# A change to a kernel

A Trainium2 kernel in raw Bass. Each change is traced through the code before it is run; then its result is given, and at the end why.

## The inputs

From the reference program:

~~~python
kernel_name = 'mk_gnn_resnorm_d4_gnn_r64_2d95d7'
~~~

The reference program's inputs, by name, type and shape:

~~~text
x: float32 [100000, 128]
src: int32 [50000]
dst: int32 [50000]
edge_attr_18: float32 [50000, 18]
edge_attr_54: float32 [50000, 54]
edge_weight: float32 [50000]
L0_gnn_W: float32 [256, 128]
L0_gnn_b: float32 [128]
L1_gnn_lin_W: float32 [128, 128]
L1_gnn_lin_b: float32 [128]
L1_gnn_f1_W1: float32 [64, 54]
L1_gnn_f1_W2: float32 [128, 64]
L1_gnn_f2_W1: float32 [64, 18]
L1_gnn_f2_W2: float32 [128, 64]
L1_gnn_conv1_rel_W: float32 [128, 128]
L1_gnn_conv1_rel_b: float32 [128]
L1_gnn_conv1_root_W: float32 [128, 128]
L1_gnn_conv2_rel_W: float32 [128, 128]
L1_gnn_conv2_rel_b: float32 [128]
L1_gnn_conv2_root_W: float32 [128, 128]
L1_gnn_lin1_W: float32 [128, 128]
L1_gnn_lin1_b: float32 [128]
L1_gnn_lin2_W: float32 [128, 128]
L1_gnn_lin2_b: float32 [128]
L1_gnn_cat_W: float32 [128, 256]
L1_gnn_cat_b: float32 [128]
L1_gnn_norm_w: float32 [128]
L1_gnn_norm_b: float32 [128]
L1_gnn_norm_ms: float32 [128]
L1_gnn_lins_W: float32 [3, 128, 128]
L1_gnn_lins_b: float32 [3, 128]
L1_gnn_final_W: float32 [128, 128]
L1_gnn_final_b: float32 [128]
L2_gnn_W: float32 [128, 128]
L2_gnn_b: float32 [128]
L3_gnn_W: float32 [128, 128]
L3_gnn_b: float32 [128]
L3_gnn_gamma: float32 [128]
L3_gnn_beta: float32 [128]
~~~

## The kernel

This version passes the check below. Parts that the changes do not touch are left out, as marked.

~~~python
import concourse.bass as bass
from concourse import mybir
from contextlib import ExitStack
F32 = mybir.dt.float32
BF16 = mybir.dt.bfloat16
I32 = mybir.dt.int32
ALU = mybir.AluOpType
ACT = mybir.ActivationFunctionType
P = 128
H = 128
G = 4
BLK = G * P
# ... lines 13 to 21 left out
DMA = 16
# ... lines 23 to 28 left out
    def sem(name):
        held.append(nc.alloc_semaphore(name=f"{phase}_{name}"))
        return held[-1]
    ctx.callback(clear)
    return sem
class Turn:
    def __init__(self, q, slot, unroll):
        self.q, self.slot, self.unroll = q, slot, unroll
    @property
    def b(self):
        return self.q * self.unroll + self.slot
    @property
    def fixed(self):
        return isinstance(self.q, int)
    def of(self, ring):
        return self.slot % ring
    def round(self, ring):
        return self.q * (self.unroll // ring) + self.slot // ring
    def back(self, lag):
        k = self.slot - lag
        return Turn(self.q + k // self.unroll, k % self.unroll, self.unroll)
    def pair(self):
        return Turn(self.q, self.slot // 2, self.unroll // 2)
    def twice(self, i):
        return Turn(self.q, 2 * self.slot + i, 2 * self.unroll)
    def live(self, n):
        return not self.fixed or 0 <= self.b < n
    def past(self, n):
        return not self.fixed or self.b >= n
# ... lines 58 to 65 left out
def after(eng, sem, count, most=None):
    if isinstance(count, int):
        count = count if most is None else min(count, most)
        if count <= 0:
            return
    eng.wait_ge(sem, count)
def landed(ring, i, parts=1):
    turns = i // ring if isinstance(i, int) else i.round(ring)
    return (turns + 1) * (DMA * parts)
def live(i, n):
    return 0 <= i < n
# ... lines 77 to 82 left out
def load_row_pair(sp, rows, table, m, sem):
    sp.dma_start(rows.rearrange("p h c -> p (h c)"),
                 table[:, 2 * m * BLK:2 * (m + 1) * BLK].broadcast_to([P, 2 * BLK])).then_inc(sem, DMA)
def turn_squares(nc, out, rows):
    return nc.vector.transpose(out, rows.rearrange("p j (c k) -> p c j k", c=4))
def store_squares(sp, table, turned, sem):
    sp.dma_start(table, turned).then_inc(sem, DMA)
def load_squares(sp, turned, table, sem):
# ... lines 91 to 96 stand in the diff
    return bank[:, :, :].rearrange("p j f -> p (j f)")
def to4(row):
    return row[:, :].unsqueeze(1).broadcast_to([P, G, H])
def per_row(v):
    return v.unsqueeze(2).broadcast_to([P, G, H])
def gather(nc, rows, table, idx, sem):
    for j in range(G):
        nc.gpsimd.indirect_dma_start(out=rows[:, j, :], out_offset=None, in_=table,
                                     in_offset=bass.IndirectOffsetOnAxis(ap=idx[:, j:j + 1], axis=0)).then_inc(sem, DMA)
def scatter(nc, table, idx, rows, sem):
    for j in range(G):
        nc.gpsimd.indirect_dma_start(out=table, out_offset=bass.IndirectOffsetOnAxis(ap=idx[:, j:j + 1], axis=0),
                                     in_=rows[:, j, :], in_offset=None, bounds_check=table.shape[0] - 1,
                                     oob_is_err=False).then_inc(sem, DMA)
COUNT, MEAN_OF, SQUARES = range(3)
PARTS = 7
# ... lines 113 to 131 left out
def transpose4(nc, bank, rows, ident):
    for j in range(G):
        i = nc.tensor.transpose(bank[:, j, :], rows[:, j, :], ident[:, :])
    return i
def split_row(nc, s, row3, part, rest, then):
    then(nc.vector.tensor_copy(part[:, :], rest[:, 0, :]))
    then(nc.vector.tensor_tensor(rest[:, 1, :], rest[:, 0, :], part[:, :], ALU.subtract))
    then(nc.vector.tensor_scalar(row3, part[:, :], s["ident"][0:3, 0:1], None, ALU.mult))
    then(nc.vector.tensor_copy(part[:, :], rest[:, 1, :]))
    then(nc.vector.tensor_tensor(rest[:, 0, :], rest[:, 1, :], part[:, :], ALU.subtract))
    then(nc.vector.scalar_tensor_tensor(row3, part[:, :], s["ident"][0:3, 1:2], row3, ALU.mult, ALU.add))
    then(nc.vector.scalar_tensor_tensor(row3, rest[:, 0, :], s["ident"][0:3, 2:3], row3, ALU.mult, ALU.add))
def build(nc, a, out, n_nodes):
    NB = a["x"].shape[0] // BLK
    EB = a["dst_rows"].shape[0] // BLK
# ... lines 147 to 150 left out
    NROWS, EROWS = NB * BLK, EB * BLK
    def dram(name, shape, dt=F32):
        return nc.dram_tensor(name, shape, dt, kind="Internal").ap()
    tab = dict(
# ... lines 155 to 157 left out
        home=dram("home", (NROWS, 1), I32), home_mask=dram("home_mask", (1, NROWS), BF16),
        cont=dram("cont_row", (1, EROWS), BF16), pen=dram("pen_row", (1, EROWS), BF16),
        ends=dram("ends_row", (1, EROWS), BF16), cnt=dram("cnt_row", (1, EROWS)), sdeg=dram("sdeg_rows9", (9, EROWS), BF16))
    with ExitStack() as top:
        def sb(name, shape, dt=F32):
            return top.enter_context(nc.sbuf_tensor(name, shape, dt))
        s = dict(
            src=sb("src_cols", [P, EB * G], I32), dst=sb("dst_cols", [P, EB * G], I32),
            scat=sb("scatter_cols", [P, EB * G], I32), at=sb("edge_row_cols", [P, EB * G], I32),
            home=sb("home_cols", [P, EB * G], I32), node=sb("node_cols", [P, NB, G], I32),
            ew=sb("edge_weight_cols", [P, EB * G]),
            ident=sb("ident", [P, P]), eps=sb("eps", [P, 2]), ones=sb("ones", [1, P]), half=sb("minus_half", [P, 32]),
            w0=sb("w0", [P, 2, H]), wsum=sb("w0_sum", [P, H]), wneg=sb("w0_neg", [P, H]), b0=sb("b0_row", [P, H]),
            lin=sb("lin", [P, H]), A1=sb("A1", [P, H]), R1=sb("R1", [P, H]), A2=sb("A2", [P, H]), R2=sb("R2", [P, H]),
# ... lines 172 to 181 left out
        ring = dict(rows=sb("ring_rows", [P, 8, G, H]), own=sb("ring_own", [P, 8, G, H]), cont=sb("ring_cont", [P, 8, BLK], BF16),
                    home=sb("ring_home", [P, 2, NB // 2, G], I32))
        def arriving(phase, **rings):
            return {m: [nc.alloc_semaphore(name=f"{phase}_{m}{i}") for i in range(n)] for m, n in rings.items()}
        to_edges1 = arriving("edges1", homes_in=4, rows_in=4, own_in=4, cont_in=2, ea_in=4, home_in=2, hT_saved=2)
        h_saved = arriving("edges1", h_saved=4)["h_saved"]
        to_edges2 = arriving("edges2", rows_in=8, own_in=8, cont_in=8)
        with ExitStack() as early:
            def eb(name, shape, dt=F32):
                return early.enter_context(nc.sbuf_tensor(name, shape, dt))
            first = dict(
                x=eb("p_x", [P, 4, G, H]), xs=eb("p_xs", [P, 2, G, H]), xd=eb("p_xd", [P, 2, G, H]),
# ... lines 194 to 207 left out
def setup(nc, a, tab, s, first, arrivals, ring, EB, NB):
    with ExitStack() as ctx:
        def sb(name, shape, dt=F32):
            return ctx.enter_context(nc.sbuf_tensor(name, shape, dt))
        sem = phase_semaphores(nc, ctx, "setup")
        W = EB * G
        NROWS, EROWS = NB * BLK, EB * BLK
# ... lines 215 to 255 left out
        loads = [(s["w0"][:, :, :], a["L0_gnn_W"].rearrange("(s k) o -> k s o", s=2)),
                 (s["lin"][:, :], a["lin_T"]), (s["cat"][:, :, :], a["cat_T"].rearrange("(s k) o -> k s o", s=2)),
# ... lines 258 to 274 left out
        def _(sp):
# ... lines 276 to 291 left out
            sp.dma_start(tab["home"].rearrange("(p r) o -> p (r o)", p=P), rownum[:, :]).then_inc(home_stored, DMA)
# ... lines 293 to 323 left out
        def _(pool):
            nc.gpsimd.memset(f2w1[:, :], 0.0).then_inc(pads_cleared, 1)
            nc.gpsimd.memset(s["ident"][:, :], 0.0).then_inc(consts, 1)
# ... lines 327 to 331 left out
            nc.gpsimd.affine_select(out=s["ident"][:, :], in_=s["ident"][:, :], compare_op=ALU.not_equal, fill=1.0,
# ... lines 333 to 335 left out
            nc.gpsimd.iota(s["node"][:, :, :].rearrange("p (b h) j -> p b (h j)", h=2), pattern=[[2 * BLK, NB // 2], [1, 2 * G]], base=0, channel_multiplier=2 * G)
            nc.gpsimd.memset(s["half"][:, :], -0.5)
# ... lines 338 to 340 left out
            gather(nc, first["xs"][:, 0], a["x"], s["src"][:, 0:G], arrivals["xs_in"][0])
            gather(nc, first["xd"][:, 0], a["x"], s["dst"][:, 0:G], arrivals["xd_in"][0])
        @block.tensor
        def _(pe):
            pe.wait_ge(masks, 5)
            pe.wait_ge(consts, 6)
            nc.tensor.matmul(ps_k[:, 0, :], pre[:, W - 1:W], s["ident"][:, :], start=True, stop=True)
            nc.tensor.matmul(ps_k[:, 1, :], cntA[:, W - 1:W], s["ident"][:, :], start=True, stop=True).then_inc(linked, 1)
# ... lines 349 to 362 left out
            for c in range(4):
                i = nc.tensor.transpose(ps_d[:, c, :], cnt_t[:, c, :], s["ident"][0:KC, 0:KC])
            i.then_inc(cnt_turned, 1)
        @block.vector
        def _(dve):
# ... lines 368 to 371 left out
            nc.vector.tensor_tensor(cont[:, :], dst_r[:, :], prv_r[:, :], ALU.is_equal).then_inc(masks, 1)
# ... lines 373 to 392 left out
            nc.vector.tensor_tensor(same[:, :], s["dst"][:, :], nxt[:, :], ALU.is_equal).then_inc(masks, 1)
# ... lines 394 to 420 left out
def nodes01(nc, a, tab, s, first, arrivals, ring, to_edges1, NB, EB):
    with ExitStack() as ctx:
        def sb(name, shape, dt=F32):
            return ctx.enter_context(nc.sbuf_tensor(name, shape, dt))
        def ps(name):
            return ctx.enter_context(nc.psum_tensor(name, [P, G, P], F32))
        sem = phase_semaphores(nc, ctx, "nodes01", sum(arrivals.values(), []))
        def col(c):
            return s["cols"][:, c:c + 1]
        x, xs, xd, pen = first["x"], first["xs"], first["xd"], first["pen"]
        v, o = sb("p_v", [P, 4, G, H]), sb("p_o", [P, 4, G, H])
        xT, x1T, xx = sb("p_xT", [P, 2, BLK]), sb("p_x1T", [P, 2, BLK]), sb("p_xx", [P, 4, BLK])
# ... lines 433 to 441 left out
        bank_t, bank_o, bank_l, bank_u, bank_h, bank_r, bank_s, bank_e = (ps(f"p_ps{i}") for i in range(8))
# ... lines 443 to 526 left out
        def _(pool):
# ... lines 528 to 539 left out
            def rows_spaced(rows, idx, sem):
# ... lines 541 to 571 left out
                    nc.gpsimd.tensor_tensor(rs[:, q.of(2), lo:hi], guard[:, q.of(2), lo:hi], s["half"][:, lo:hi],
                                            ALU.pow).then_inc(rooted, 1)
# ... lines 574 to 585 left out
        def _(pe):
# ... lines 587 to 594 left out
            def step(t):
                e = t.pair().back(1)
                even = t.slot % 2 == 0
                if t.live(NB):
                    pe.wait_ge(x_in[t.pair().of(2)], landed(2, t.pair()))
                    bank_t_left(t)
                    transpose4(nc, bank_t, x[:, t.of(4)], s["ident"]).then_inc(x_turned, 1)
# ... lines 602 to 615 left out
                if t.live(NB):
                    pe.wait_ge(x_copied, t.b + 1)
                    after(pe, biased, t.b)
                    for j in range(G):
                        i = nc.tensor.matmul(bank_o[:, j, :], xT[:, t.of(2), tile(j)], s["w0"][:, 0, :],
# ... lines 621 to 628 left out
                if n.live(NB):
# ... lines 630 to 634 left out
                    transpose4(nc, bank_t, o[:, n.of(4)], s["ident"]).then_inc(x1_turned, 1)
                if even and e.live(EB):
                    pe.wait_ge(xs_in[e.of(2)], landed(2, e, G))
                    after(pe, scanned, e.b)
                    transpose4(nc, bank_s, xs[:, e.of(2)], s["ident"]).then_inc(s_turned, 1)
# ... lines 640 to 656 left out
                if even and e.live(EB):
                    pe.wait_ge(xd_in[e.of(2)], landed(2, e, G))
# ... lines 659 to 664 left out
                    transpose4(nc, bank_t, xd[:, e.of(2)], s["ident"]).then_inc(xd_turned, 1)
# ... lines 666 to 671 left out
                if n.live(NB):
                    pe.wait_ge(x1_copied, n.b + 1)
                    after(pe, h1_ready, n.b)
                    nc.tensor.matmul(flat(bank_l), s["lin"][:, :], x1T[:, n.of(2), :],
# ... lines 676 to 678 left out
        def _(act):
# ... lines 680 to 683 left out
            def step(t):
                even = t.slot % 2 == 0
                if t.live(NB):
                    act.wait_ge(x_turned, t.b + 1)
                    after(act, product, t.b - 1)
                    nc.scalar.activation(xT[:, t.of(2), :], flat(bank_t), ACT.Copy).then_inc(x_copied, 1)
# ... lines 690 to 693 left out
                if n.live(NB):
                    act.wait_ge(u_done1, n.b + 1)
                    after(act, cat_done, n.b - 1)
                    nc.scalar.activation(h1[:, n.of(2), :], flat(bank_l), ACT.Silu, bias=col(B1)).then_inc(h1_ready, 1)
# ... lines 698 to 703 left out
                if n.live(NB):
                    act.wait_ge(x1_turned, n.b + 1)
                    after(act, lined, n.b - 1)
                    nc.scalar.activation(x1T[:, n.of(2), :], flat(bank_t), ACT.Copy).then_inc(x1_copied, 1)
                n = t.back(2)
                if n.live(NB):
                    q, c = n.pair(), n.slot % 2 * G
                    act.wait_ge(scaled, q.b + 1)
                    if n.past(4):
                        act.wait_ge(saved[q.of(2)], landed(2, q.back(2)))
# ... lines 714 to 716 left out
                e = t.pair().back(1)
                if even and e.live(EB):
                    act.wait_ge(xd_turned, e.b + 1)
                    after(act, e_product, e.b - 1)
                    nc.scalar.activation(xdT[:, e.of(2), :], flat(bank_t), ACT.Copy).then_inc(xd_copied, 1)
                q = t.pair().back(1)
                e = q.back(1)
                if even == (t.fixed and t.b >= NB) and e.live(EB):
                    act.wait_ge(scaled, q.b + 1)
                    if e.past(2):
                        act.wait_ge(e_saved[e.of(2)], landed(2, e.back(2)))
# ... lines 728 to 734 left out
                if n.live(NB):
                    act.wait_ge(lined, n.b + 1)
                    after(act, r0_ready, n.b - 3)
                    nc.scalar.activation(xx[:, n.of(4), :], flat(bank_l), ACT.Silu, bias=col(LIN_B)).then_inc(active, 1)
            staggered(act, FIRST, NB, STEPS, UNROLL, step)
        @block.vector
        def _(dve):
            def residual(i, n):
# ... lines 743 to 746 left out
                elif n.past(4):
                    dve.wait_ge(h_saved[n.pair().of(2)], landed(2, n.pair().back(2)))
                nc.vector.tensor_tensor(hs[i + 1][:, n.of(4 if i == 2 else 2), :], act_out[i][:, :], hs[i][:, n.of(2), :],
                                        ALU.add).then_inc(r_added[i], 1)
            def step(t):
                even = t.slot % 2 == 0
                e = t.pair().back(1)
# ... lines 754 to 759 left out
                n, q = t, t.pair()
                if n.live(NB):
                    c = n.slot % 2 * G
# ... lines 763 to 766 left out
                    dve.wait_ge(x_in[q.of(2)], landed(2, q))
                    nc.vector.scalar_tensor_tensor(v[:, n.of(4)], v[:, n.of(4)], 0.0, x[:, n.of(4)],
                                                   ALU.max, ALU.add).then_inc(summed, 1)
                q = t.pair().back(1)
# ... lines 771 to 777 left out
                n, q = t, t.pair()
                if n.live(NB):
                    c = n.slot % 2 * G
# ... lines 781 to 786 left out
                n = t.pair().back(3)
                if even and n.live(EB):
                    dve.wait_ge(e_applied, n.b + 1)
                    if n.past(2):
                        dve.wait_ge(squares_saved[n.of(2)], landed(2, n.back(2)))
                    turn_squares(nc, oeT[:, n.of(2), :], oe[:, n.of(2)]).then_inc(e_squared, 1)
                if even and e.live(EB):
                    dve.wait_ge(s_turned, e.b + 1)
                    dve.wait_ge(pen_in[e.of(2)], landed(2, e))
                    after(dve, scanned, e.b)
                    after(dve, e_product, e.b - 1)
                    nc.vector.tensor_tensor_scan(run[:, e.of(2), :], pen[:, e.of(2), :], flat(bank_s),
                                                 initial=run[:, 1 - e.of(2), BLK - 1:BLK] if e.past(1) else 0.0,
# ... lines 800 to 805 left out
                if n.live(NB):
# ... lines 807 to 809 left out
                    nc.vector.scalar_tensor_tensor(hs[0][:, n.of(2), :], flat(bank_h), col(CAT_B), xx[:, n.of(4), :],
                                                   ALU.add, ALU.add).then_inc(r0_ready, 1)
                q = t.pair()
                if not even and e.live(EB):
                    dve.wait_ge(e_biased, e.b + 1)
                    dve.wait_ge(xd_in[e.of(2)], landed(2, e, G))
# ... lines 816 to 859 left out
            def step_and_more(t):
                step(t)
                if t.fixed and t.b == LATE:
                    bias_rows(s["b2x3"], s["b2"]).then_inc(b2_split, 1)
                if t.fixed and t.b == LATE + 2:
                    bias_rows(s["b3x3"], s["b3"])
                if t.fixed and t.b == LATE + 4:
                    default_row()
                if t.fixed and t.b == LATE + 6:
                    degrees()
                if t.fixed and t.b == LATE + 8:
# ... lines 871 to 874 left out
def edges1(nc, a, tab, s, ring, to_edges1, h_saved, NB, EB, LAST):
    with ExitStack() as ctx:
        def sb(name, shape, dt=F32):
            return ctx.enter_context(nc.sbuf_tensor(name, shape, dt))
        def ps(name):
            return ctx.enter_context(nc.psum_tensor(name, [P, G, P], F32))
        sem = phase_semaphores(nc, ctx, "edges1", sum(to_edges1.values(), []))
        def col(c):
            return s["cols"][:, c:c + 1]
# ... lines 884 to 890 stand in the diff
        hs = [sb(f"q_r{i}", [P, 2, BLK]) for i in range(3)] + [ring["own"][:, 4:8].rearrange("p r j f -> p r (j f)")]
        act_out = [sb(f"q_s{i}", [P, BLK]) for i in range(3)]
        last = sb("q_last", [P, BLK])
        hn, hm = sb("q_hn", [P, 4, BLK]), sb("q_hm", [P, 2, BLK])
        nmask = sb("q_nmask", [P, 4, BLK], BF16)
        NC = 2
        CB = NB // NC
        home, at_home = ring["home"], sb("q_at_home", [P, NB, G])
# ... lines 899 to 901 left out
        bank_t, bank_l, bank_f1, bank_f2, bank_u1, bank_u2, bank_h, bank_r = (ps(f"q_ps{i}") for i in range(8))
        homes_in, rows_in, own_in, cont_in, ea_in, home_in, hT_saved = (
# ... lines 904 to 909 stand in the diff
             "scanned2", "u_done1", "u_done2", "h1_ready", "h2_ready", "cat_done", "r0_ready", "masked", "e_counted",
             "n_masked", "n_counted"))
        compared, bounded, mask_stored = sem("compared"), sem("bounded"), sem("mask_stored")
        shared, gathered, added = sem("shared"), sem("gathered"), sem("added")
        r_done, r_act, r_added = ([sem(f"{m}{i}") for i in range(3)] for m in ("r_done", "r_act", "r_added"))
        MASK_AT, DENSE_AT, DENSE_LAG = 5, 8, 1
        STEPS = EB + 3
        UNROLL, FIRST, LOOP_TO = 4, 16, EB // 4 * 4
        def dense(t):
            behind = DENSE_AT - DENSE_LAG
# ... lines 920 to 928 stand in the diff
        def _(sp):
            home_v = tab["home"].rearrange("(b p h) o -> p b (h o)", p=P, h=2 * G)
            for c in range(NC):
                sp.dma_start(home[:, c].rearrange("p (b h) j -> p b (h j)", h=2),
                             home_v[:, c * NB // 4:(c + 1) * NB // 4, :]).then_inc(home_in[c], DMA)
            for t in range(EB + 10):
                if t == DENSE_AT:
# ... lines 936 to 942 stand in the diff
                for m in (m.b for m in dense(Turn(t // UNROLL, t % UNROLL, UNROLL))):
                    after(sp, n_masked, 2 * m - 2)
# ... lines 945 to 962 left out
                    load_row_pair(sp, ends[:, e % 4:e % 4 + 2, :], tab["ends"], e // 2, ends_in[e // 2 % 2])
                e = t - 6
# ... lines 965 to 970 stand in the diff
            def pause(j):
                if j == G - 1:
# ... lines 973 to 975 left out
            for t in range(EB + 2):
                if t == MASK_AT + 1:
                    pool.wait_ge(compared, NC)
                    nc.gpsimd.affine_select(out=spare[:, :], in_=at_home[:, NB - 2:NB, :].rearrange("p h j -> p (h j)"), compare_op=ALU.is_ge, fill=0.0,
                                            base=LAST - 1, pattern=[[-1, 2 * G]], channel_multiplier=-2 * G).then_inc(bounded, 1)
                e = t - 2
# ... lines 982 to 988 stand in the diff
                            in_offset=bass.IndirectOffsetOnAxis(ap=s["home"][:, e * G + j:e * G + j + 1], axis=0)).then_inc(
                                rows_in[e % 4], DMA)
                        pause(j)
                if 4 <= t < EB:
                    after(pool, r_act[1], t - 8)
                    for j in range(G):
                        k = t * G + j
                        nc.gpsimd.indirect_dma_start(
                            out=s["home"][:, k:k + 1], out_offset=None, in_=tab["home"],
                            in_offset=bass.IndirectOffsetOnAxis(ap=s["src"][:, k:k + 1], axis=0)).then_inc(
                                homes_in[t % 4], DMA)
                        pause(j)
# ... lines 1001 to 1011 stand in the diff
                    after(pe, r_act[2], n.b)
                    nc.tensor.matmul(flat(bank_r), s["lins"][:, 0, :], hs[0][:, n.of(2), :],
                                     start=True, stop=True).then_inc(r_done[0], 1)
                n = t.back(1)
                if n.live(EB):
                    pe.wait_ge(active_o, n.b + 1)
                    after(pe, h1_ready, n.b)
                    nc.tensor.matmul(flat(bank_u1), s["R1"][:, :], xx[:, n.of(2), :], start=True, stop=False)
                    pe.wait_ge(scanned1, n.b + 1)
# ... lines 1021 to 1029 stand in the diff
                    pe.wait_ge(r_added[0], n.b + 1)
                    nc.tensor.matmul(flat(bank_r), s["lins"][:, 1, :], hs[1][:, n.of(2), :],
                                     start=True, stop=True).then_inc(r_done[1], 1)
                n = t.back(1)
                if n.live(EB):
                    after(pe, h2_ready, n.b)
                    nc.tensor.matmul(flat(bank_u2), s["R2"][:, :], xx[:, n.of(2), :], start=True, stop=False)
# ... lines 1037 to 1039 left out
                if t.live(EB):
                    pe.wait_ge(ea_in[t.of(4)], landed(4, t, 2))
# ... lines 1042 to 1060 left out
                if t.live(EB):
                    pe.wait_ge(own_in[t.of(4)], landed(4, t, 4))
                    pe.wait_ge(active_g, t.b + 1)
                    nc.tensor.matmul(flat(bank_l), s["lin"][:, :], by_row(flat(own[:, t.of(4)])),
                                     start=True, stop=True).then_inc(lined_o, 1)
# ... lines 1066 to 1072 stand in the diff
                                                    s["ident"][:, :])
                        i.then_inc(turned, 1)
            staggered(pe, FIRST, LOOP_TO, STEPS, UNROLL, step)
        @block.scalar
        def _(act):
            def residual(i, n):
                act.wait_ge(r_done[i], n.b + 1)
# ... lines 1080 to 1090 stand in the diff
                n = t.back(1)
                if n.live(EB):
                    act.wait_ge(u_done1, n.b + 1)
                    after(act, cat_done, n.b - 1)
                    nc.scalar.activation(h1[:, n.of(2), :], flat(bank_u1), ACT.Silu, bias=col(B1)).then_inc(h1_ready, 1)
                if t.live(EB):
                    act.wait_ge(lined_g, t.b + 1)
                    after(act, mul2, t.b - 1)
                    nc.scalar.activation(xs[:, t.of(2), :], flat(bank_l), ACT.Silu, bias=col(LIN_B)).then_inc(active_g, 1)
# ... lines 1100 to 1108 left out
                    residual(2, n)
                if t.live(EB):
                    act.wait_ge(lined_o, t.b + 1)
# ... lines 1112 to 1120 stand in the diff
        def _(dve):
            def residual(i, n):
                dve.wait_ge(r_act[i], n.b + 1)
# ... lines 1124 to 1126 left out
                elif n.fixed and n.b == 0:
                    for q in range(2):
                        dve.wait_ge(hT_saved[q], DMA * (NB // 4))
                elif n.past(4):
                    dve.wait_ge(h_saved[n.of(4)], landed(4, n.back(4)))
# ... lines 1132 to 1134 left out
            def mask_pair(m):
                for n in (m.twice(0), m.twice(1)):
                    dve.wait_ge(hn_in[m.of(2)], landed(2, m))
                    dve.wait_ge(nmask_in[m.of(2)], landed(2, m))
# ... lines 1139 to 1154 left out
            def add_parts():
                dve.wait_ge(gathered, PARTS - 1)
                means, squares = s["parts"][:, 0:PARTS - 1, 0], s["parts"][:, 0:PARTS - 1, 1]
                nc.vector.scalar_tensor_tensor(s["spare7"][:, :], means, 1.0, means, ALU.mult, ALU.mult).then_inc(added, 1)
                dve.wait_ge(added, 1)
                nc.vector.tensor_tensor(squares, s["spare7"][:, :], squares, ALU.add).then_inc(added, 1)
# ... lines 1161 to 1170 stand in the diff
                n = t.back(3)
                if n.live(EB):
                    dve.wait_ge(r_added[2], n.b + 1)
                    dve.wait_ge(ends_in[n.pair().of(2)], landed(2, n.pair()))
# ... lines 1175 to 1179 left out
                if t.fixed and t.b in PART_AT:
# ... lines 1181 to 1188 left out
                if t.fixed and t.b == EB + 1:
# ... lines 1190 to 1195 left out
                if t.live(EB):
# ... lines 1197 to 1199 left out
                    nc.vector.tensor_tensor(m1[:, :], flat(bank_f1), xs[:, t.of(2), :], ALU.mult).then_inc(mul1, 1)
                    after(dve, scanned2, t.b)
                    nc.vector.tensor_tensor(m2[:, :], flat(bank_f2), xs[:, t.of(2), :], ALU.mult).then_inc(mul2, 1)
                n = t.back(1)
                if n.live(EB):
                    dve.wait_ge(cat_done, n.b + 1)
                    after(dve, r_done[0], n.b - 1)
# ... lines 1207 to 1212 stand in the diff
                    dve.wait_ge(mul1, t.b + 1)
                    after(dve, u_done1, t.b - 1)
                    nc.vector.tensor_tensor_scan(run1[:, k, :], cont[:, t.of(4), :], m1[:, :],
                                                 initial=run1[:, prev, BLK - 1:BLK] if t.past(1) else 0.0,
                                                 op0=ALU.mult, op1=ALU.add).then_inc(scanned1, 1)
                    dve.wait_ge(mul2, t.b + 1)
                    after(dve, u_done2, t.b - 1)
                    nc.vector.tensor_tensor_scan(run2[:, k, :], cont[:, t.of(4), :], m2[:, :],
                                                 initial=run2[:, prev, BLK - 1:BLK] if t.past(1) else 0.0,
                                                 op0=ALU.mult, op1=ALU.add).then_inc(scanned2, 1)
                if t.fixed and t.b < 2:
                    c = t.b
                    dve.wait_ge(home_in[c], DMA)
                    nc.vector.tensor_tensor(at_home[:, c * CB:(c + 1) * CB, :], home[:, c],
                                            s["node"][:, c * CB:(c + 1) * CB, :], ALU.is_equal).then_inc(compared, 1)
                if t.fixed and t.b == 2:
                    share = share_of_all(NB, EB, LAST)
                    nc.vector.tensor_scalar(s["shares"][:, 0:1], col(NORM_MS), share, None, ALU.mult).then_inc(shared, 1)
                    dve.wait_ge(shared, 1)
                    nc.vector.scalar_tensor_tensor(s["shares"][:, 1:2], s["shares"][:, 0:1], -2.0 * share, s["shares"][:, 0:1],
                                                   ALU.add, ALU.mult).then_inc(shared, 1)
                if t.fixed and t.b == MASK_AT - 1:
                    dve.wait_ge(bounded, 1)
                    nc.vector.tensor_copy(at_home[:, NB - 2:NB, :].rearrange("p h j -> p (h j)"), spare[:, :]).then_inc(compared, 1)
            staggered(dve, FIRST, SUM_FROM, STEPS, UNROLL, step)
def nodes23(nc, tab, s, ring, to_edges2, h_saved, NB, EB, LAST):
    with ExitStack() as ctx:
        def sb(name, shape, dt=F32):
            return ctx.enter_context(nc.sbuf_tensor(name, shape, dt))
        def ps(name):
            return [ctx.enter_context(nc.psum_tensor(f"{name}{i}", [P, G, P], F32)) for i in range(2)]
        sem = phase_semaphores(nc, ctx, "nodes23", h_saved)
# ... lines 1245 to 1261 left out
        bank_n, bank_t, bank_o = ps("r_ps_n"), ps("r_ps_t"), ps("r_ps_o")
# ... lines 1263 to 1268 left out
        (normed, summed, squared, e_counted, guarded, rooted, inverted, dis_done, y_ready, turned, copied, product,
         summed2, counted2, scaled2, x3_ready, summed3, counted3, kept) = (sem(m) for m in (
             "normed", "summed", "squared", "e_counted", "guarded", "rooted", "inverted", "dis_done", "y_ready",
             "turned", "copied", "product", "summed2", "counted2", "scaled2", "x3_ready", "summed3", "counted3", "kept"))
# ... lines 1273 to 1323 left out
        def _(pool):
            nc.gpsimd.memset(guard[:, :, :], 1.0).then_inc(cleared, 1)
            nc.gpsimd.memset(zeros3[:, :], 0.0).then_inc(cleared, 1)
            for t in range(TAIL):
                u = t - 1
                if live(u, EB):
# ... lines 1330 to 1332 left out
                    for n in (2 * u, 2 * u + 1):
                        i, c = item(n), n % 2 * G
                        if u >= 3:
                            pool.wait_ge(y_saved[u % 3], landed(3, u - 3))
# ... lines 1337 to 1340 left out
                    if u >= 3:
                        pool.wait_ge(ye_saved[u % 3], landed(3, u - 3))
# ... lines 1343 to 1358 left out
            for b in range(6):
                gather(nc, ring["rows"][:, b], tab["t2"], s["home"][:, b * G:(b + 1) * G], to_edges2["rows_in"][b])
        @block.tensor
        def _(pe):
            pe.wait_ge(shifted, 1)
            nc.tensor.matmul(bank_row[:, :], tv3[:, :], s["fin"][:, :], start=True, stop=True).then_inc(row_product, 1)
            def norm(i):
                pe.wait_ge((he_in if i % 3 == 2 else h_in)[i // 3 % 2], landed(2, i // 3))
# ... lines 1367 to 1381 left out
            def layer2_turn(n):
                pe.wait_ge(y_ready, item(n) + 1)
                after(pe, copied, n - 1)
                transpose4(nc, bank_t[n % 2], y[:, item(n) % 9], s["ident"]).then_inc(turned, 1)
            def layer2(n):
                pe.wait_ge(copied, n + 1)
# ... lines 1388 to 1411 left out
        def _(act):
            act.wait_ge(chain, 5)
            nc.scalar.activation(c1(SD), c1(V2), ACT.Sqrt, bias=s["eps"][:, 0:1]).then_inc(std_done, 1)
            def square(t, c):
# ... lines 1416 to 1422 left out
                i_sq.then_inc(squared, 1)
            def layer2_copy(n):
                act.wait_ge(turned, n + 1)
                after(act, product, n - 3)
                nc.scalar.activation(yT[:, n % 4, :], flat(bank_t[n % 2]), ACT.Copy).then_inc(copied, 1)
            def layer2_apply(n):
                u, c = n // 2, n % 2 * G
                act.wait_ge(scaled2, u + 1)
                if n >= 4:
                    act.wait_ge(x3_saved[u % 2], landed(2, u - 2))
# ... lines 1433 to 1454 left out
        def _(dve):
# ... lines 1456 to 1460 left out
            means, squares = s["parts"][:, PARTS - 1, 0:1], s["parts"][:, PARTS - 1, 1:2]
            then(part_of_stats(nc, s, PARTS - 1))
            then(nc.vector.scalar_tensor_tensor(squares, means, means, squares, ALU.mult, ALU.add))
# ... lines 1464 to 1481 left out
            def sum_up(i):
                dve.wait_ge(normed, i + 1)
                dve.wait_ge((xe_in if i % 3 == 2 else x_in)[i // 3 % 2], landed(2, i // 3))
# ... lines 1485 to 1513 left out
            for t in range(ROUNDS + 1):
# ... lines 1515 to 1545 left out
                if t < ROUNDS:
# ... lines 1547 to 1554 left out
                    if t < EB:
                        dve.wait_ge(squared, 2 * t + 2)
# ... lines 1557 to 1560 left out
def default_half(nc, dve, x3, rs3, u, at, x3_in, o_ready, defaulted, s):
    m = u.pair()
    dve.wait_ge(x3_in[m.of(4)], landed(4, m))
# ... lines 1564 to 1567 left out
def default_half_out(nc, act, o, x3, rs3, u, o_saved, defaulted, o_ready, s):
    m = u.pair()
    act.wait_ge(defaulted, u.b + 1)
    if m.past(4):
        act.wait_ge(o_saved[m.of(4)], landed(4, m.back(4)))
# ... lines 1573 to 1577 left out
def edges2(nc, tab, s, ring, to_edges2, out, NB, EB):
    with ExitStack() as ctx:
        def sb(name, shape, dt=F32):
            return ctx.enter_context(nc.sbuf_tensor(name, shape, dt))
        def ps(name):
            return [ctx.enter_context(nc.psum_tensor(f"{name}{i}", [P, G, P], F32)) for i in range(4)]
        sem = phase_semaphores(nc, ctx, "edges2", sum(to_edges2.values(), []))
        RING, UNROLL, FIRST, LOOP_TO = 8, 8, 16, EB // 8 * 8
# ... lines 1586 to 1588 left out
        rows, own, cont, sdeg = ring["rows"], ring["own"], ring["cont"], sb("t_sdeg", [9 * G, 8, P], BF16)
# ... lines 1590 to 1596 left out
        rows_in, own_in, cont_in = to_edges2["rows_in"], to_edges2["own_in"], to_edges2["cont_in"]
# ... lines 1598 to 1610 left out
        def _(sp):
            def pair(tile, m):
                return tile[:, m % 4].rearrange("p (h j) f -> p h (j f)", h=2)
            for m in range(4):
                sp.dma_start(pair(x3, m), x3_v[m]).then_inc(x3_in[m], DMA)
            for t in range(EB + TO_STORE):
# ... lines 1617 to 1627 left out
                if t % 2 == 0 and 4 <= m < EB // 2:
                    after(sp, default_ready, 2 * (m - 4) + 2)
                    sp.dma_start(pair(x3, m), x3_v[m]).then_inc(x3_in[m % 4], DMA)
                m = (t - 5) // 2
                if t % 2 == 1 and live(m, EB // 2):
                    sp.wait_ge(default_ready, 2 * m + 2)
                    sp.dma_start(default_v[m], pair(default_o, m)).then_inc(default_saved[m % 4], DMA)
# ... lines 1635 to 1647 left out
        def _(pe):
            def step(t):
                e = t.back(TO_PRODUCT)
                if e.live(EB):
                    pe.wait_ge(sdeg_in[e.of(8)], landed(8, e))
# ... lines 1653 to 1660 left out
                if t.live(EB):
                    pe.wait_ge(added, t.b + 1)
                    after(pe, scanned, t.b - 3)
                    transpose4(nc, bank_s[t.of(4)], both[:, t.of(4)], s["ident"]).then_inc(turned, 1)
            staggered(pe, FIRST, LOOP_TO, EB + TO_PRODUCT, UNROLL, step)
        @block.scalar
        def _(act):
            def step(t):
# ... lines 1669 to 1674 left out
                if e.live(EB):
                    act.wait_ge(own_in[e.of(8)], landed(8, e))
# ... lines 1677 to 1683 left out
                if e.live(EB):
                    act.wait_ge(scaled, e.b + 1)
                    if e.past(4):
                        act.wait_ge(saved[e.of(4)], landed(4, e.back(4)))
# ... lines 1688 to 1693 left out
        def _(dve):
            def step(t):
                if t.live(EB):
                    dve.wait_ge(rows_in[t.of(RING)], landed(RING, t, G))
                    dve.wait_ge(own_in[t.of(8)], landed(8, t))
                    after(dve, turned, t.b - 3)
                    nc.vector.tensor_tensor(both[:, t.of(4)], rows[:, t.of(RING)], own[:, t.of(8)], ALU.add).then_inc(added, 1)
# ... lines 1701 to 1708 left out
                if e.live(EB):
                    dve.wait_ge(turned, e.b + 1)
                    dve.wait_ge(cont_in[e.of(8)], landed(8, e))
# ... lines 1712 to 1753 left out
def edges3(nc, tab, s, out, NB, EB, LAST):
    with ExitStack() as ctx:
        def sb(name, shape, dt=F32):
            return ctx.enter_context(nc.sbuf_tensor(name, shape, dt))
        def ps(name):
            return [ctx.enter_context(nc.psum_tensor(f"{name}{i}", [P, G, P], F32)) for i in range(4)]
        sem = phase_semaphores(nc, ctx, "edges3")
        RING, UNROLL, FIRST = 4, 8, 16
# ... lines 1762 to 1767 left out
        rows, weighted = sb("u_rows", [P, RING, G, H]), sb("u_weighted", [P, 4, G, H])
# ... lines 1769 to 1775 left out
        rows_in = [sem(f"rows_in{i}") for i in range(RING)]
# ... lines 1777 to 1791 left out
        def _(sp):
            def pair(tile, m):
                return tile[:, m % 4].rearrange("p (h j) f -> p h (j f)", h=2)
            for m in range(4):
                sp.dma_start(pair(x3, m), x3_v[DONE + m]).then_inc(x3_in[m], DMA)
            for t in range(-2, EB + TO_SUM):
# ... lines 1798 to 1802 left out
                if t % 2 == 1 and 4 <= m < NP - DONE:
                    sp.wait_ge(o_ready, 2 * (m - 4) + 2)
                    sp.dma_start(pair(x3, m), x3_v[DONE + m]).then_inc(x3_in[m % 4], DMA)
                m = (t + 1) // 2
                if t % 2 == 1 and live(m, NP - DONE):
                    sp.wait_ge(o_ready, 2 * m + 2)
                    if DONE + m == NP - 1:
                        sp.dma_start(o_last, pair(o, m)[0:LAST // (2 * G)]).then_inc(o_saved[m % 4], DMA)
                    else:
                        sp.dma_start(o_v[DONE + m], pair(o, m)).then_inc(o_saved[m % 4], DMA)
# ... lines 1813 to 1817 left out
                if live(e, EB):
                    after(sp, appliedA, e - 3)
                    sp.wait_ge(y_saved[e % 4], landed(4, e))
# ... lines 1821 to 1841 left out
        def _(pe):
            def step(t):
# ... lines 1844 to 1853 left out
                if t.live(EB):
                    pe.wait_ge(weighed, t.b + 1)
                    after(pe, scanned, t.b - 3)
                    transpose4(nc, bank_s[t.of(4)], weighted[:, t.of(4)], s["ident"]).then_inc(turned, 1)
            staggered(pe, FIRST, EB // 4 * 4, EB + TO_PRODUCT, UNROLL, step)
        @block.scalar
        def _(act):
            def step(t, fill, drain):
                e = t.back(TO_COPY)
                if fill and e.live(EB):
                    act.wait_ge(product, e.b + 1)
                    if e.past(4):
                        act.wait_ge(y_saved[e.of(4)], landed(4, e.back(4)))
                    nc.scalar.activation(yo[:, e.of(4)].rearrange("p j f -> p (j f)"), flat(bank_o[e.of(4)]),
                                         ACT.Copy).then_inc(y_copied, 1)
# ... lines 1869 to 1884 left out
                if drain and e.live(EB):
                    act.wait_ge(scaledB, e.b + 1)
                    if e.past(4):
                        act.wait_ge(scattered[e.of(4)], landed(4, e.back(4), G))
# ... lines 1889 to 1896 left out
        def _(dve):
            def step(t, fill, drain):
                if fill and t.live(EB):
                    dve.wait_ge(rows_in[t.of(RING)], landed(RING, t, G))
# ... lines 1901 to 1904 left out
                if drain and e.live(EB):
                    k = e.of(2)
                    dve.wait_ge(y_in[e.of(4)], landed(4, e))
# ... lines 1908 to 1920 left out
                if fill and e.live(EB):
                    dve.wait_ge(turned, e.b + 1)
                    dve.wait_ge(cont_in[e.of(4)], landed(4, e))
# ... lines 1924 to 1941 left out
                if drain and e.live(EB):
# ... lines 1943 to 1948 left out
                    dve.wait_ge(own_in[e.of(4)], landed(4, e))
# ... lines 1950 to 2000 left out
~~~

## The check

Each version is built for the chip and then run in the instruction-level simulator with its race detector on. The run must end, and the outputs must be finite and agree with the reference within bounds. A version can fail by a data race, a semaphore race, a deadlock, NaN or inf, wrong values, a read of memory that it has not written, or a refusal by the build. The simulator fills memory that was never written with NaN and refuses most reads of bytes that still belong to an earlier tile.

## Change 1, to the kernel above

~~~diff
--- before.py
+++ after.py
@@ -91,6 +91,12 @@
     for c in range(4):
         sp.dma_start(turned[32 * c:32 * (c + 1)].rearrange("k (r f) -> k r f", r=4),
                      table.rearrange("(r k) (c f) -> c k r f", r=4, c=4)[c]).then_inc(sem, DMA)
+def swap_groups(sp, across, turned, sem):
+    for a in range(4):
+        for c in range(4):
+            sp.dma_start(across[32 * c:32 * (c + 1), a], turned[32 * a:32 * (a + 1), c]).then_inc(sem, DMA)
+def by_column(across):
+    return across.rearrange("p a (j i) -> p j a i", j=G)
 def by_row(turned):
     return turned.rearrange("p (r j i) -> p j r i", r=4, j=G)
 def flat(bank):
@@ -884,7 +890,8 @@
         rows, own = ring["rows"][:, 0:4], ring["rows"][:, 4:8]
         ea = ring["own"]
         cont, ends = ring["cont"], sb("q_ends", [P, 4, BLK], BF16)
-        xT, xs, xx = sb("q_xT", [P, 2, BLK]), sb("q_xs", [P, 2, BLK]), sb("q_xx", [P, 2, BLK])
+        squares, xT = sb("q_squares", [P, 2, 4, 2, P]), sb("q_xT", [P, 2, 4, 2, P])
+        xs, xx = sb("q_xs", [P, 2, BLK]), sb("q_xx", [P, 2, BLK])
         m1, m2 = sb("q_m1", [P, BLK]), sb("q_m2", [P, BLK])
         run1, run2 = sb("q_run1", [P, 2, BLK]), sb("q_run2", [P, 2, BLK])
         h1, h2 = sb("q_h1", [P, 2, BLK]), sb("q_h2", [P, 2, BLK])
@@ -904,6 +911,7 @@
             to_edges1[m] for m in ("homes_in", "rows_in", "own_in", "cont_in", "ea_in", "home_in", "hT_saved"))
         ends_in = [sem(f"ends_in{i}") for i in range(2)]
         hn_in, nmask_in = ([sem(f"{m}{i}") for i in range(2)] for m in ("hn_in", "nmask_in"))
+        squared, xT_in = sem("squared"), [sem(f"xT_in{i}") for i in range(2)]
         (turned, copied, lined_g, lined_o, active_g, active_o, f_ready, mul1, mul2, scanned1, scanned2, u_done1, u_done2,
          h1_ready, h2_ready, cat_done, r0_ready, masked, e_counted, n_masked, n_counted) = (sem(m) for m in (
              "turned", "copied", "lined_g", "lined_o", "active_g", "active_o", "f_ready", "mul1", "mul2", "scanned1",
@@ -920,9 +928,7 @@
             if t.fixed and t.b < DENSE_AT + behind:
                 return [Turn(m // UNROLL, m % UNROLL, UNROLL) for m in (2 * (t.b - DENSE_AT), 2 * (t.b - DENSE_AT) + 1) if m >= 0]
             return [t.back(DENSE_LAG)] if t.back(DENSE_LAG).live(EB) else []
-        def turned_before(t):
-            b = t if isinstance(t, int) else t.b
-            return b + (2 if not isinstance(b, int) or b > MASK_AT else 0)
+        TURN_AHEAD = 3
         idle, paused = sb("q_idle", [P, 8]), sem("paused")
         block = ctx.enter_context(nc.Block())
         @block.sync
@@ -936,7 +942,7 @@
                     for q in range(2):
                         sp.wait_ge(hT_saved[q], DMA * (NB // 4))
                 if t == MASK_AT + 2:
-                    sp.wait_ge(copied, MASK_AT + 3)
+                    sp.wait_ge(copied, 2)
                     sp.dma_start(tab["home_mask"].rearrange("o (c q p) -> (o q) c p", q=MC, p=P),
                                  mask16[:, :, :]).then_inc(mask_stored, DMA)
                     sp.wait_ge(mask_stored, DMA)
@@ -965,6 +971,11 @@
                 if live(e, EB):
                     sp.wait_ge(r_added[2], e + 1)
                     sp.dma_start(tab["eT"][e], hs[3][:, e % 4, :]).then_inc(h_saved[e % 4], DMA)
+                if t % 2 == 0 and live(t, EB):
+                    q = t // 2
+                    sp.wait_ge(squared, t + 2)
+                    after(sp, lined_g, t - 2)
+                    swap_groups(sp, xT[:, q % 2], squares[:, q % 2], xT_in[q % 2])
         @block.gpsimd
         def _(pool):
             pauses = [0]
@@ -982,7 +993,7 @@
                 if e >= 2 and live(e, EB):
                     pool.wait_ge(homes_in[e % 4], landed(4, e, G))
                     if e >= 4:
-                        pool.wait_ge(turned, turned_before(e - 4) + 1)
+                        pool.wait_ge(squared, e - 3)
                     for j in range(G):
                         nc.gpsimd.indirect_dma_start(
                             out=rows[:, e % 4, j, :], out_offset=None, in_=tab["t1"],
@@ -1001,11 +1012,6 @@
         @block.tensor
         def _(pe):
             def step(t):
-                before = turned_before(t)
-                if t.live(EB):
-                    pe.wait_ge(rows_in[t.of(4)], landed(4, t, G))
-                    after(pe, copied, before)
-                    transpose4(nc, bank_t, rows[:, t.of(4)], s["ident"]).then_inc(turned, 1)
                 n = t.back(2)
                 if n.live(EB):
                     pe.wait_ge(r0_ready, n.b + 1)
@@ -1021,9 +1027,10 @@
                     nc.tensor.matmul(flat(bank_u1), s["A1"][:, :], run1[:, n.of(2), :],
                                      start=False, stop=True).then_inc(u_done1, 1)
                 if t.live(EB):
-                    pe.wait_ge(copied, before + 1)
+                    q = t.pair()
+                    pe.wait_ge(xT_in[q.of(2)], landed(2, q, 16))
                     after(pe, active_o, t.b)
-                    nc.tensor.matmul(flat(bank_l), s["lin"][:, :], xT[:, t.of(2), :],
+                    nc.tensor.matmul(flat(bank_l), s["lin"][:, :], by_column(xT[:, q.of(2), :, t.slot % 2]),
                                      start=True, stop=True).then_inc(lined_g, 1)
                 n = t.back(2)
                 if n.live(EB):
@@ -1066,7 +1073,7 @@
                 if t.fixed and t.b == MASK_AT:
                     pe.wait_ge(compared, NC + 1)
                     for half, chunks in enumerate((range(0, 4), range(4, 7))):
-                        pe.wait_ge(copied, before + 1 + half)
+                        after(pe, copied, half)
                         for c in chunks:
                             i = nc.tensor.transpose(bank_t[0:MC, c % 4, :],
                                                     at_home[:, :, :].rearrange("p b j -> p (b j)")[:, c * MC:(c + 1) * MC],
@@ -1080,11 +1087,6 @@
                 after(act, r_added[i], n.b)
                 nc.scalar.activation(act_out[i][:, :], flat(bank_r), ACT.Silu, bias=col(LS0 + i)).then_inc(r_act[i], 1)
             def step(t):
-                before = turned_before(t)
-                if t.live(EB):
-                    act.wait_ge(turned, before + 1)
-                    after(act, lined_g, t.b - 1)
-                    nc.scalar.activation(xT[:, t.of(2), :], flat(bank_t), ACT.Copy).then_inc(copied, 1)
                 n = t.back(2)
                 if n.live(EB):
                     residual(0, n)
@@ -1112,9 +1114,9 @@
                     after(act, r0_ready, t.b - 1)
                     nc.scalar.activation(xx[:, t.of(2), :], flat(bank_l), ACT.Silu, bias=col(LIN_B)).then_inc(active_o, 1)
                 if t.fixed and t.b == MASK_AT:
-                    act.wait_ge(turned, before + 2)
+                    act.wait_ge(turned, 1)
                     nc.scalar.activation(mask16[:, 0:4, :], bank_t[0:MC, 0:4, :], ACT.Copy).then_inc(copied, 1)
-                    act.wait_ge(turned, before + 3)
+                    act.wait_ge(turned, 2)
                     nc.scalar.activation(mask16[:, 4:7, :], bank_t[0:MC, 0:3, :], ACT.Copy).then_inc(copied, 1)
             staggered(act, FIRST, LOOP_TO, STEPS, UNROLL, step)
         @block.vector
@@ -1161,10 +1163,23 @@
                 dve.wait_ge(added, 2)
                 nc.vector.tensor_reduce(s["sums"][:, :], s["parts"][:, 0:PARTS - 1, :].rearrange("p i k -> p k i"),
                                         mybir.AxisListType.X, ALU.add).then_inc(added, 1)
+            def turn(e):
+                q = e.pair()
+                dve.wait_ge(rows_in[e.of(4)], landed(4, e, G))
+                if e.past(4):
+                    dve.wait_ge(xT_in[q.of(2)], landed(2, q.back(2), 16))
+                turn_squares(nc, squares[:, q.of(2), :, e.slot % 2].rearrange("p c (j i) -> p c j i", j=G),
+                             rows[:, e.of(4)]).then_inc(squared, 1)
             def step(t):
                 n = t.back(3)
                 if n.live(EB):
                     residual(2, n)
+                if t.fixed and t.b == 0:
+                    for b in range(2):
+                        turn(t.back(-b))
+                e = t.back(-TURN_AHEAD)
+                if e.past(4) and e.live(EB):
+                    turn(e)
                 n = t.back(2)
                 if n.live(EB):
                     residual(0, n)
@@ -1207,6 +1222,9 @@
                     after(dve, r_added[0], n.b - 1)
                     nc.vector.scalar_tensor_tensor(hs[0][:, n.of(2), :], flat(bank_h), col(CAT_B), xx[:, n.of(2), :],
                                                    ALU.add, ALU.add).then_inc(r0_ready, 1)
+                if t.fixed and t.b == 0:
+                    for b in range(2, TURN_AHEAD + 1):
+                        turn(t.back(-b))
                 if t.live(EB):
                     dve.wait_ge(cont_in[t.pair().of(2)], landed(2, t.pair()))
                     k, prev = t.of(2), 1 - t.of(2)
~~~

### Trace

1. Hunks in order.
 - Helpers: `swap_groups` issues 16 SP DMAs per call, each +16 on one semaphore. `by_column` is a read view.
 - Buffers: `xT` goes from [P,2,BLK] to [P,2,4,2,P]; `squares` of that shape is new.
 - Semaphores: `squared` and `xT_in[0..1]` are new. `turned_before` goes, and `TURN_AHEAD = 3` comes.
 - SP: the mask store waits `copied` 2. A swap runs at the end of even iterations.
 - Pool: the reuse wait on `rows` moves from `turned` to `squared, e - 3`.
 - PE: the row transpose into `bank_t` and its waits on `rows_in` and `copied` go. The `lined_g` matmul waits `xT_in` and reads `by_column(...)`. The mask waits are renumbered.
 - ACT: the copy into `xT` and its waits on `turned` and `lined_g` go. The mask waits are renumbered.
 - DVE: `turn(e)` is new: edges 0, 1 early in step 0, edges 2, 3 later in step 0, and edge t+3 near the start of step t from t=1.

2. Space. Old `xT`: 2*512*4 = 4096 B. New `squares` and `xT`: 2*4*2*128*4 = 8192 B each. Growth is 12288 B per partition. The phase total cannot be formed, since many allocations are left out, so this stays open and small.

3. Is the data layout right? The in view is `p c j k`, and the out view is `p c j i` with i = 32. Blockwise, squares[32a+k, c, b, 32j+i] = rows[32a+i, j, 32c+k]. The DMA `across[32c.., a] <- turned[32a.., c]` moves [32,2,128] to [32,2,128], giving xT[32c+k, a, b, 32j+i]. `by_column` yields (j, a, i), so column 128j+32a+i holds node 32a+i of group j and the partition is feature 32c+k. That equals the old `flat(bank_t)` content. DVE reads and writes SBUF at 32x32 block granularity, with input and output both starting at partition 0; the matmul moving operand is fp32 SBUF with partitions from dim 0. The layout holds.

4. Can `xT` be overwritten early? The swap for pair q at t=2q waits `lined_g` ≥ t-2, so edges t-4 and t-3, the last readers of slot q%2, are done. For q=2, t=4 the wait is 2, covering edges 0 and 1. PE waits `landed(2, q, 16)`: 256 for q=0 and 1, 512 for q=2 and 3. The 16 DMAs share a semaphore, but only the full total is waited for, and pair q+2 is issued only after both matmuls of pair q. Closed by `after(sp, lined_g, t - 2)`.

5. Can `squares` be overwritten under the DMA? `turn(e)` for e ≥ 4 waits `xT_in[q.of(2)]` at `landed(2, q.back(2), 16)`: for e=4, q=2, that is 256 on xT_in[0], pair 0 landed, so its source was read. SP issues pair 0 at t=0 after `squared` ≥ 2, which edges 0 and 1 supply. Closed by that wait.

6. Is `rows` reuse safe? Its former reader was PE, released by `turned`. The reader is now the DVE transpose, released by `squared`; Pool for e=4 waits `squared` ≥ 1, edge 0. The DVE increments in edge order, so the count names the edge. No race there.

7. The mask path. `copied` and `turned` now count only mask work. PE at t=5: half 0 waits nothing, transposes, `turned`=1; ACT copies, `copied`=1; PE half 1 waits 1, `turned`=2; ACT copies, `copied`=2; SP at t=7 waits 2. The counts agree.

8. Who supplies the rows that `turn` waits for, and when? Pool gathers edge e at iteration t=e+2 for e ≥ 2: edges 2 and 3 at t=4 and 5. Edges 0 and 1 must come from before the phase; those lines are left out. DVE step 0 calls turn(2) and turn(3). Pool at t=4 and 5 shows `homes_in` waits and `r_act[1]` with count t-8 < 0, which returns. `pause` is partly left out. No printed wait there needs DVE step 0 finished, so step 0 can pass.

9. DVE step 1. `e = t.back(-TURN_AHEAD)`: k = 1+3 = 4, giving Turn(1, 0, 4), b = 4. `e.past(4)` holds, so turn(4) runs near the top of the step. It waits `rows_in[0]` ≥ landed(4, 4, G) = (1+1)*64 = 128. Edge 0 gave 64; the other 64 come from Pool's gather of edge 4, at Pool t=6.

10. Pool t=6 is `MASK_AT + 1` with MASK_AT = 5. Before `e = t - 2` it executes `pool.wait_ge(compared, NC)`, NC = 2. Who increments `compared`? The `if t.fixed and t.b < 2:` block, once in DVE step 0 and once in step 1, at the end of each step, after the scans. The third increment, at step 4, waits `bounded`, which is signalled by the Pool instruction behind this same wait. So by the printed lines `compared` is 1 while DVE stands in step 1.

11. Can the circle open? DVE step 1 is in order: turn(4) stands before the second comparison. Pool is in order: the `compared` wait stands before the edge 4 gather. DVE needs rows_in[0]=128 from Pool, and Pool needs compared=2 from DVE. In the old code the PE waited for those rows at step 4, so DVE step 1 could finish its comparison first. The lead of three edges moved that demand ahead of it. Neither side depends on timing.

12. Remaining places. In the rolled loop `live` is always true, so t+3 could overrun EB; the DVE loop ends at `SUM_FROM`, whose value is left out. SP's pair swap at t=4 needs edges 4 and 5 turned, so it stalls behind the same circle.

13. Weighing. Layout and buffer reuse hold. Space is unresolved and would be met earlier only if the 12 KiB did not fit. The certain fault is the cycle: DVE step 1 in `turn(4)` on `rows_in[0]`, Pool t=6 on `compared`. The forecast is a deadlock near the start of edges1.

Verdict before the run: it deadlocks (chance of passing: 3 in 100).

### Result

The version deadlocked.

~~~text
DeadlockException: Deadlock detected!
simulate(): machine quiescent with 12 timeline(s) still parked — deadlock:
  Core 0: DVE waits for PL, PL waits for DVE.
  The program has branches, so an instruction said to be still to come may never run.
  Core 0: DVE is stuck at I-15092 (EventSemaphore, just before kernel.py:87): edges1_rows_in0 (Sem104) is 64 and must be >= 128. PL I-10873 (DMACopy, kernel.py:998) would add 16, but comes 3 instructions after I-10868, where PL is stuck; 95 more instructions would add to it.
  Core 0: PL is stuck at I-10868 (TensorScalarAffineSelect, kernel.py:990): edges1_compared (Sem180) is 1 and must be >= 2. DVE I-15108 (TensorTensor, kernel.py:1244) would add 1, but comes 9 instructions after I-15092, where DVE is stuck; 1 more instruction would add to it.
  Core 0: SP is stuck at I-8481 (EventSemaphore, just before kernel.py:92): edges1_f_ready (Sem165) is 2 and must be >= 3. PE I-13818 (Matmult, kernel.py:1052) would add 1, but comes 17 instructions after I-13794, where PE is stuck; 19 more instructions would add to it.
  Core 0: ACT is stuck at I-14619 (Activation, kernel.py:1088): edges1_r_done0 (Sem186)
~~~

## Trying a fix

Steps 9 to 11 found this circle: `edges1_rows_in0` at 64 of 128 is `turn(4)` in DVE step 1, and `edges1_compared` at 1 of 2 is Pool at t=6. Both comparisons must precede `turn(4)`; placing them in step 0 keeps the lead of three edges.

~~~diff
--- before.py
+++ after.py
@@ -1239,9 +1239,9 @@
                                                  initial=run2[:, prev, BLK - 1:BLK] if t.past(1) else 0.0,
                                                  op0=ALU.mult, op1=ALU.add).then_inc(scanned2, 1)
-                if t.fixed and t.b < 2:
-                    c = t.b
-                    dve.wait_ge(home_in[c], DMA)
-                    nc.vector.tensor_tensor(at_home[:, c * CB:(c + 1) * CB, :], home[:, c],
-                                            s["node"][:, c * CB:(c + 1) * CB, :], ALU.is_equal).then_inc(compared, 1)
+                if t.fixed and t.b == 0:
+                    for c in range(NC):
+                        dve.wait_ge(home_in[c], DMA)
+                        nc.vector.tensor_tensor(at_home[:, c * CB:(c + 1) * CB, :], home[:, c],
+                                                s["node"][:, c * CB:(c + 1) * CB, :], ALU.is_equal).then_inc(compared, 1)
                 if t.fixed and t.b == 2:
                     share = share_of_all(NB, EB, LAST)
~~~

SP issues both `home` loads before its loop, so DVE step 0 can finish both comparisons. Pool then passes t=6 and gathers edge 4. No count, buffer or increment total changes; the third increment of `compared` still waits for `bounded` in step 4. Two risks remain: SP's cut-off line shows a wait for `f_ready` 3 that may stand before a swap the PE needs, and `SUM_FROM` may let `t + 3` overrun EB in the rolled loop. A pass is more likely than not. Chance of passing: 77 in 100.

The patched version passed the check.

The run confirms the cure for the check; the patched version was not run on a chip. The lead of three edges stays. Given up is some slack: DVE now waits for `home_in[1]` before step 1. "SP's cut-off line" is wrong: SP's line is whole, and the cut one is ACT's. The two risks about the `f_ready` wait and `SUM_FROM` were guesses at left-out lines; neither showed as a failure.

## Why change 1 failed

Each queue stops at an unmet wait, so a wait may not stand ahead of an increment on which its own producer depends. The rule comes from the code and the message. The Trainium skill's page on debugging hangs lists unsatisfiable semaphore waits as a cause of hangs, so a chip would hang too (not run).

Before the change, PE took the demand for edge 4 in its own step 4, off the DVE queue.

The trace in hindsight. Steps 9 to 11 decided it, and step 11 joined the two demands into the cycle.

Step 12 is imprecise. It says SP "stalls behind the same circle" at its swap at t=4. That swap does need `squared` at 6, but the message has SP parked on `edges1_f_ready`, so the swap is not the wait that stopped SP.

The space doubt of step 2 is settled, since the kernel was built and simulated. The layout of step 3 and the mask counts of step 7 are not settled by the deadlocked run, but the patched version leaves both unchanged and passed. Step 8 rested on left-out lines for edges 0 and 1 and for `pause`.

To carry over. When a semaphore wait moves to another engine or to an earlier place in a queue, list the increments that stand later on that engine's queue and check that the producer of the awaited data does not depend on one of them first, directly or through other queues.
